# A change to a kernel

A Trainium2 kernel in raw Bass. Each change is traced through the code before it is run; then its result is given, and at the end why.

## The inputs

From the reference program:

~~~python
kernel_name = 'mk_xattn_ffn_d4_seqx_r8_ebc1c0'
~~~

The reference program's inputs, by name, type and shape:

~~~text
x: float32 [8, 128, 128]
ctx_1024: float32 [8, 128, 128]
L0_ffn_w_gate: float32 [512, 128]
L0_ffn_w_up: float32 [512, 128]
L0_ffn_w_down: float32 [128, 512]
L1_xattn_wq_w: float32 [128, 128]
L1_xattn_wq_b: float32 [128]
L1_xattn_wk_w: float32 [128, 128]
L1_xattn_wk_b: float32 [128]
L1_xattn_wv_w: float32 [128, 128]
L1_xattn_wv_b: float32 [128]
L1_xattn_proj_w: float32 [128, 128]
L1_xattn_proj_b: float32 [128]
L1_ffn_w_router: float32 [128, 8]
L1_ffn_w1: float32 [8, 128, 512]
L1_ffn_w2: float32 [8, 512, 128]
L1_ffn_bias: float32 [1, 1, 128]
L2_xattn_Wq: float32 [128, 128]
L2_xattn_bq: float32 [128]
L2_xattn_Wk: float32 [128, 128]
L2_xattn_bk: float32 [128]
L2_xattn_Wv: float32 [128, 128]
L2_xattn_bv: float32 [128]
L2_xattn_Wo: float32 [128, 128]
L2_xattn_bo: float32 [128]
L2_ffn_Wr: float32 [128, 8]
L2_ffn_br: float32 [8]
L2_ffn_W_up: float32 [4, 128, 341]
L2_ffn_b_up: float32 [4, 341]
L2_ffn_W_down: float32 [8, 341, 128]
L2_ffn_b_down: float32 [8, 128]
L3_xattn_Wq: float32 [128, 128]
L3_xattn_bq: float32 [128]
L3_xattn_Wk: float32 [128, 128]
L3_xattn_bk: float32 [128]
L3_xattn_Wv: float32 [128, 128]
L3_xattn_bv: float32 [128]
L3_xattn_Wo: float32 [128, 128]
L3_xattn_bo: float32 [128]
L3_xattn_temperature: float32 [16, 1, 1]
L3_ffn_Wg: float32 [128, 8]
L3_ffn_W1: float32 [8, 128, 512]
L3_ffn_b1: float32 [8, 512]
L3_ffn_W2: float32 [8, 512, 128]
L3_ffn_b2: float32 [8, 128]
~~~

## The kernel

This version passes the check below. Parts that the changes do not touch are left out, as marked.

~~~python
from contextlib import ExitStack
import concourse.bass as bass
from concourse import mybir
B = 8
P = 128
D = 128
NH = 16
DK = D // NH
NG = 4
GH = NH // NG
GW = GH * DK
NPART = P // GW
VW = DK + 1
F = 512
NC = F // P
# ... lines 16 to 20 left out
EGRP = 2
NEG = E // EGRP
F2 = int(D * 4 * (2.0 / 3.0))
NC2 = -(-F2 // P)
FC2 = -(-F2 // NC2)
FROWS2 = [min(FC2, F2 - c * FC2) for c in range(NC2)]
TOP_ATTN = 32
ROUNDS = TOP_ATTN // 8
U = 4
# ... lines 30 to 53 left out
MOE1 = dict(m_var=1, m_rstd=1, m_xn=1, m_xnT_ps=1, m_xnT=1, lg_ps=1, lg=1, lmax=1, lexp=1, cnt_ps=1, cnt=1, gates=1,
            h_ps=E, hT=E, y_ps=E, ym=E, xm=E + 1)
# ... lines 56 to 61 left out
LAYER = {"attn1": 0, "attn2": 1, "attn3": 2}
class Counts:
    def __init__(self):
        self.before, self.each, total = {}, {}, {}
# ... lines 66 to 74 left out
    def of(self, phase, what, b, n=1):
        return b * self.each[phase][what] + (self.before[phase][what] + n)
class Chain:
    def __init__(self, eng, sem):
        self.eng, self.sem, self.n, self.it, self.per = eng, sem, 0, None, 0
# ... lines 80 to 86 left out
        self.it, self.per, self.at0 = it, per, self.n
    def done(self, turns):
        assert self.n - self.at0 == self.per, f"{self.n - self.at0} marked in a turn, not {self.per}"
        self.n, self.it = self.at0 + self.per * turns, None
def build(nc, a, out):
    with ExitStack() as ctx:
        def sb(name, shape, dt=F32):
            return ctx.enter_context(nc.sbuf_tensor("sb_" + name, shape, dt))
        def sem(name):
            return ctx.enter_context(nc.semaphore(name))
        bank = [ctx.enter_context(nc.psum_tensor(f"bank{i}", [P, 512], F32)) for i in range(8)]
# ... lines 98 to 100 left out
        A_BANK, O_BANK = bank[6], bank[7]
        H_BANK, Y_BANK = bank[0:2], bank[4:6]
# ... lines 103 to 107 left out
        xnT_all = ctx_tok
        ctxT = sb("ctxT", [P, T])
        k_st = sb("k_st", [P, GH, NG, B, P], F32R)
# ... lines 111 to 150 left out
        p_sb = sb("p_sb", [P, NG, GH, P])
        pt_sb = sb("pt_sb", [P, 2, GH, P])
        rden = sb("rden", [P, 2, NH])
        on = sb("on", [P, 2, D])
# ... lines 155 to 161 left out
        probT = shared[0:E, 0:2, :].rearrange("p r k -> p (r k)")
# ... lines 163 to 178 left out
        hT = sb("hT", [P, 2, NC, P])
        hT3 = k_part[:, :, 0:F].bitcast(F32).rearrange("p a (c k) -> p a c k", c=NC)
        wbT = hT[:, :, :, :].rearrange("p a c k -> p (a c k)").bitcast(BF16)[:, 0:3 * 512]\
# ... lines 182 to 184 left out
        early = w2[:, :, :, :].rearrange("p e c d -> p (e c d)")
        w_raw = early[:, 0:12 * D].rearrange("p (m i) -> p m i", m=12)
        wb_raw = early[:, 12 * D:12 * D + 3 * 512].rearrange("p (m i) -> p m i", m=3)
        wr = sb("wr", [P, 3, E])
        b1_col = sb("b1_col", [P, E, NC])
        b2_sb = sb("b2_sb", [E, 2, D])
# ... lines 191 to 203 left out
        seen = sb("seen", [P, E])
        seen_b = sb("seen_b", [P, 2, E], BF16)
        fits = sb("fits", [P, 2, E])
        gates = sb("gates", [P, 2, E])
        gsum = sb("gsum", [P, 2, 3])
        gT = sb("gT", [E, 2, P])
# ... lines 210 to 215 stand in the diff
        lsum_all = sb("lsum_all", [P, B])
        rsum_all = sb("rsum_all", [P, B])
        prob = sb("prob", [P, B, E])
        gates_all = lg_all
        ec8 = sb("ec8", [E, 2, 8])
        ve_all = sb("ve_all", [P, B])
# ... lines 222 to 226 left out
        of = counts.of
        ld_x, ld_ctx, ld_w, ld_bit = sem("ld_x"), sem("ld_ctx"), sem("ld_w"), sem("ld_bit")
        ld_small, ld_moe1, ld_moe3, ld_ec = sem("ld_small"), sem("ld_moe1"), sem("ld_moe3"), sem("ld_ec")
# ... lines 230 to 234 left out
        v0_ready = sem("v0_ready")
        wsum_ready = sem("wsum_ready")
        wtot_ps = sem("wtot_ps")
        wb_ready = sem("wb_ready")
        wbT_ps = sem("wbT_ps")
        wbT_ready = sem("wbT_ready")
# ... lines 241 to 247 stand in the diff
        k_lower = sem("k_lower")
        k_split = sem("k_split")
        k_placed = sem("k_placed")
        v_ps = sem("v_ps")
        v_ready = sem("v_ready")
        lg_all_ready = sem("lg_all_ready")
# ... lines 254 to 258 left out
        probT_ready = sem("probT_ready")
# ... lines 260 to 267 left out
        def hold(eng, what, value):
            eng.wait_ge(what, value)
            if not isinstance(value, int):
                eng.sem_inc(held, 1)
        def batches(eng, step, lead, lag, own=None, marks=0):
# ... lines 273 to 275 left out
            with eng.Fori(0, middle) as it:
                if own:
                    own.turn(it, marks)
                for u in range(2):
                    step(it * 2 + (lag + u), (lag + u) % 2, lambda k: True)
            if own:
                own.done(middle)
            for b in range(lag + 2 * middle, B + lag):
                step(b, b % 2, lambda k: 0 <= b + k < B)
        def xb_of(b):
            return x_res[:, bass.ds(b, 1), :].rearrange("p b d -> p (b d)")
# ... lines 287 to 292 stand in the diff
        n_small = [0]
        @block.sync
        def _(sp):
            sp.dma_start(ctx_tok[:, :, :], a["ctx_1024"].rearrange("b p d -> p b d")).then_inc(ld_ctx, 16)
            sp.dma_start(x_res[:, :, :], a["x"].rearrange("b p d -> p b d")).then_inc(ld_x, 16)
            for i, name in enumerate(("L0_ffn_w_gate", "L0_ffn_w_up")):
                sp.dma_start(wb_raw[:, i, :].rearrange("p (c i) -> p c i", c=NC),
                             a[name].rearrange("(c p) i -> p c i", p=P)).then_inc(ld_bit, 16)
            sp.dma_start(wb_raw[:, 2, :], a["L0_ffn_w_down"]).then_inc(ld_bit, 16)
# ... lines 302 to 304 left out
            for i, name in enumerate(mats):
                sp.dma_start(w_raw[:, i, :], a[name]).then_inc(ld_w, 16)
            temp = a["L3_xattn_temperature"].rearrange("h a b -> (h a b)")
            sp.dma_start(temp_row[:, :], temp.partition_broadcast(P)).then_inc(ld_w, 16)
            def small(dst, src):
                sp.dma_start(dst, src, allow_slow_non_contiguous=True).then_inc(ld_small, 16)
# ... lines 311 to 314 left out
            for i, (q, k, v, o) in enumerate(names):
# ... lines 316 to 330 left out
            small(b2_sb[:, 0, :], a["L2_ffn_b_down"])
            small(b2_sb[:, 1, :], a["L3_ffn_b2"])
            for e in range(E):
                small(b1_col[:, e, :], a["L3_ffn_b1"][e].rearrange("(c p) -> p c", p=P))
            for g in range(NEG):
                for c, n in enumerate(FROWS2):
                    small(bu2[0:n, g, c:c + 1],
                          a["L2_ffn_b_up"][g, c * FC2:c * FC2 + n].rearrange("(f o) -> f o", o=1))
            def place_keys(i):
                for half in range(2):
                    sp.wait_ge(k_split, B * (i - 1) + HB * (half + 1))
                    sp.wait_ge(s["s_ps"], of(KEY_PHASES[i - 1], "s_ps", B - 1, NG))
                    for part in range(NPART):
                        for j in range(GH):
                            lo = GW * part + DK * j
                            sp.dma_start(
                                k_st[lo:lo + DK, j, :, HB * half:HB * (half + 1), :]
                                .rearrange("p g b k -> p g (b k)").bitcast(F32),
                                k_part[lo:lo + DK, :, HALF * half:HALF * (half + 1)].bitcast(F32)).then_inc(k_placed, 16)
            sp.wait_ge(ctxT_ready, 2)
            sp.wait_ge(w_ready, 3)
            sp.wait_ge(wb_ready, 1)
            for e in range(E):
                if e == 0:
                    sp.wait_ge(wbT_ps, 1)
                sp.dma_start(w1[:, e, :], a["L1_ffn_w1"][e]).then_inc(ld_moe1, 16)
                sp.dma_start(w2[:, e, :, :], a["L1_ffn_w2"][e].rearrange("(c p) d -> p c d", p=P)).then_inc(ld_moe1, 16)
            place_keys(2)
            sp.wait_ge(s["y_ps"], of("moe1", "y_ps", B - 1, E))
            sp.dma_start(wu2, a["L2_ffn_W_up"].rearrange("g d f -> d g f")).then_inc(ld_ec, 16)
# ... lines 361 to 367 stand in the diff
                sp.dma_start(w2[:, e, :, :], a["L3_ffn_W2"][e].rearrange("(c p) d -> p c d", p=P)).then_inc(ld_moe3, 16)
            for b in range(B):
                sp.wait_ge(s["x"], of("moe3", "x", b))
                sp.dma_start(out[b], x_res[:, b, :]).then_inc(stored, 16)
            sp.wait_ge(stored, 16 * B)
        SMALL = 16 * n_small[0]
        @block.gpsimd
        def _(pool):
# ... lines 376 to 393 left out
            def split_keys(i, b, p):
                part = k_part[:, :, bass.ds(b * P, P)]
                hold(pool, k_evac, b + (B * i + 1))
# ... lines 397 to 403 left out
                pool.tensor_tensor(part[rows], k_raw[rows, p, :, :], part[rows], ALU.subtract).then_inc(k_split, 1)
                pool.wait_ge(k_split, b + (B * (i - 1) + 1))
# ... lines 406 to 408 left out
            def bitffn(ph):
# ... lines 410 to 414 left out
                pool.wait_ge(k_placed, 1)
# ... lines 416 to 418 left out
            def split(ph, b, p):
                hold(pool, s["qb"], of(ph, "qb", b))
                if not (isinstance(b, int) and b < 2):
                    hold(pool, s["s_ps"], of(ph, "s_ps", b - 1, 0))
# ... lines 423 to 428 left out
            def bring_values(ph, b, p):
                if not (isinstance(b, int) and b < 2):
                    pool.wait_ge(s["pv"], of(ph, "pv", b - 1, 0))
                pool.tensor_copy(v_cur[:, p, :, 0:VW], v_aug[:, bass.ds(b, 1), :, :].rearrange("p b h v -> p (b h) v"))\
                    .then_inc(s["vc"], 1)
            def experts_and_attention(mo, at):
                def add_expert(b, p, e):
                    hold(pool, s["ym"], of(mo, "ym", b, e + 1))
                    hold(pool, s["xm"], of(mo, "xm", b, e + 1))
                    pool.tensor_tensor(xb_of(b), xb_of(b), ys[:, e % 2, :], ALU.add).then_inc(s["xm"], 1)
                def shift(b, g):
                    pool.wait_ge(s["topk"], of(at, "topk", b, g + 1))
                    if not (isinstance(b, int) and b == 0):
                        hold(pool, s["pt_ps"], of(at, "pt_ps", b, g + 1 - 4))
                    pool.tensor_tensor(p_sb[:, g, :, :], ss[:, g % 2, :, :],
# ... lines 444 to 446 left out
                def select(b, g):
                    pool.wait_ge(s["ex"], of(at, "ex", b, 2 * g + 2))
                    pool.tensor_tensor(p_sb[:, g, :, :], p_sb[:, g, :, :], sel[:, g % 2, :, :],
                                       ALU.subtract).then_inc(s["psel"], 1)
                def step(b, p, has):
                    for g in range(NG):
                        if g == 1 and has(3):
                            pool.wait_ge(s["m_var"], of(mo, "m_var", b + 3))
                            pool.tensor_tensor(m_rstd[:, :], m_ve[:, :], minus_half[:, :], ALU.pow).then_inc(s["m_rstd"], 1)
# ... lines 456 to 462 stand in the diff
                            shift(b1, g1)
                        if g == 3 and has(1):
                            split(at, b + 1, 1 - p)
                            if isinstance(b, int) and b < 0:
                                pool.wait_ge(v_ready, 4)
                            bring_values(at, b + 1, 1 - p)
                        if has(k1):
                            select(b1, g1)
                        if g == 0 and has(1):
                            add_expert(b + 1, 1 - p, E - 1)
                        if g == 0 and has(2):
                            hold(pool, s["m_xn"], of(mo, "m_xn", b + 2))
# ... lines 475 to 483 left out
            def attention(ph):
                layer = LAYER.get(ph)
# ... lines 486 to 491 left out
                if layer is None:
                    pool.wait_ge(v0_ready, 1)
                else:
                    pool.wait_ge(v_ready, 2 * (layer + 1))
# ... lines 496 to 507 left out
            pool.wait_ge(k_placed, 16 * PLACES * 2 + 1)
            with pool.Fori(0, B // 2) as it:
                for u in range(2):
                    split_keys(3, it * 2 + u, u)
            attention("attn3")
            with pool.Fori(0, B // U) as it:
                for u in range(U):
                    scale_of("moe3", it * U + u, u % 2)
        @block.tensor
# ... lines 517 to 522 stand in the diff
                for i in range(4):
                    ins = pe.transpose(bank[half][:, P * i:P * (i + 1)], ctx_tok[:, 4 * half + i, :], ident[:, :])
                ins.then_inc(tr_ps, 1)
            pe.wait_ge(ld_w, 16 * 13)
            for layer in range(3):
                for i in range(4):
                    ins = pe.transpose(bank[2 + layer][:, P * i:P * (i + 1)], w_raw[:, 4 * layer + i, :], ident[:, :])
                ins.then_inc(tr_ps, 1)
            def project_keys(i, b, to, used=None):
                if used is not None:
                    pe.wait_ge(k_evac, used)
                for g in range(NG):
                    w = id_rep[:, g, :, :] if i == 0 else wk_rep[:, i - 1, g, :, :]
                    ins = pe.matmul(to[:, P * g:P * (g + 1)], w.rearrange("p a f -> p (a f)"),
                                    ctxT[:, bass.ds(b * P, P)], start=True, stop=True)
                ins.then_inc(k_ps, 1)
# ... lines 539 to 545 left out
            def attention(ph):
                layer = LAYER.get(ph)
# ... lines 548 to 551 left out
                def front_q(b, p):
                    pe.wait_ge(s["xnT"], of(ph, "xnT", b))
                    for g in range(NG):
                        w = id_rep[:, g, :, :] if layer is None else wq_rep[:, layer, g, :, :]
# ... lines 556 to 558 left out
                def scores(b, p, g):
# ... lines 560 to 562 left out
                    pe.matmul(S_BANK[g % 2][:, :], q_st[:, p, P * g:P * (g + 1)],
                              k_st[:, :, g, bass.ds(b, 1), :].rearrange("p j b k -> p j (b k)"),
                              start=True, stop=True).then_inc(s["s_ps"], 1)
                def turn_weights(b, g):
                    pe.wait_ge(s["p"], of(ph, "p", b, g + 1))
                    pe.wait_ge(s["pt"], of(ph, "pt", b, g + 1 - 2))
                    for j in range(GH):
                        ins = pe.transpose(PT_BANK[g % 2][:, P * j:P * (j + 1)], p_sb[:, g, j, :], ident[:, :])
                    ins.then_inc(s["pt_ps"], 1)
                def products(b, p, g):
# ... lines 573 to 576 left out
                    for j in range(GH):
                        ins = pe.matmul(O_BANK[GW * j:GW * (j + 1), P * g:P * (g + 1)], v_cur[:, p, GH * g + j, :],
                                        pt_sb[:, g % 2, j, :], start=True, stop=True, tile_position=(0, GW * j))
                    ins.then_inc(s["pv"], 1)
                def turn_back(b):
                    pe.wait_ge(s["oT"], of(ph, "oT", b))
                    pe.wait_ge(s["on"], of(ph, "on", b, 0))
                    for g in range(NG):
                        ins = pe.transpose(W_BANK[:, P * g:P * (g + 1)], oT_sb[:, g, :], ident[:, :])
                    ins.then_inc(s["oq_ps"], 1)
                def turn_output(b, p):
                    pe.wait_ge(s["on"], of(ph, "on", b))
                    if not (isinstance(b, int) and b == 0):
                        pe.wait_ge(s["x"], of(ph, "x", b - 1))
                    pe.transpose(R_BANK[:, 0:P], on[:, p, :], ident[:, :]).then_inc(s["onT_ps"], 1)
                def project_output(b, p):
                    pe.wait_ge(s["onT"], of(ph, "onT", b))
                    pe.matmul(R_BANK[:, 0:D], onT[:, p, :], wo_T[:, layer, :], start=True, stop=True).then_inc(s["o_ps"], 1)
                def step(b, p, has):
                    for g in range(NG):
                        b2, g2, k2 = slot(b, g, 2)
                        if has(k2):
                            turn_weights(b2, g2)
                        if g < NG - 1 and has(0):
# ... lines 601 to 606 stand in the diff
                        if g == 1 and has(-2) and layer is not None:
                            turn_output(b - 2, p)
                        if g == 1 and has(2):
                            front_t(b + 2, p)
                        if g == 2 and has(-2) and layer is not None:
# ... lines 612 to 625 stand in the diff
                scores(0, 0, 0)
                batches(pe, step, LAG, LAG)
            def experts_and_attention(mo, at):
                layer = LAYER[at]
                def inner(b, p, e):
                    pe.wait_ge(s["hT"], of(mo, "hT", b, e + 1 - 2))
# ... lines 632 to 634 left out
                    ins.then_inc(s["h_ps"], 1)
                def outer(b, e):
                    pe.wait_ge(s["hT"], of(mo, "hT", b, e + 1))
                    pe.wait_ge(s["ym"], of(mo, "ym", b, e))
                    for c in range(NC):
                        ins = pe.matmul(Y_BANK[1][:, 0:D], hT[:, e % 2, c, :], w2[:, e, c, :],
                                        start=(c == 0), stop=(c == NC - 1))
                    ins.then_inc(s["y_ps"], 1)
                def step(b, p, has):
                    for g in range(NG):
                        if has(0):
# ... lines 646 to 648 left out
                            pe.matmul(S_BANK[0][:, :], q_st[:, p, P * g:P * (g + 1)],
                                      k_st[:, :, g, bass.ds(b, 1), :].rearrange("p j b k -> p j (b k)"),
                                      start=True, stop=True).then_inc(s["s_ps"], 1)
                        if isinstance(b, int) and b < -1:
                            unit = (b + LEAD) * NG + g
                            project_keys(2, unit, bank[7 * (unit % 2)], 2 * B + unit - 1 if unit >= 2 else None)
# ... lines 655 to 661 left out
                        if g == 2 and has(-1):
                            pe.wait_ge(s["oT"], of(at, "oT", b - 1))
                            if not (isinstance(b, int) and b == 1):
# ... lines 665 to 672 left out
                        if has(k2):
# ... lines 674 to 677 left out
                            for j in range(GH):
                                ins = pe.matmul(O_BANK[GW * j:GW * (j + 1), P * g2:P * (g2 + 1)],
# ... lines 680 to 688 left out
                        if g == 1 and has(3):
                            pe.wait_ge(s["m_xn"], of(mo, "m_xn", b + 3))
                            if b is not None and not (isinstance(b, int) and b == -LEAD):
# ... lines 692 to 712 left out
                        b1, g1, k1 = slot(b, g, 1)
                        if has(k1):
                            pe.wait_ge(s["psel"], of(at, "psel", b1, g1 + 1))
                            pe.wait_ge(s["pt"], of(at, "pt", b1, g1))
# ... lines 717 to 723 left out
                    if isinstance(b, int) and b == -1:
                        pe.wait_ge(k_evac, 3 * B)
                        pe.wait_ge(v_ready, 4)
                        pe.wait_ge(k_placed, 16 * PLACES * 2 * layer + 1)
# ... lines 728 to 732 left out
            def bitffn(ph):
# ... lines 734 to 742 left out
                def step(b, p, has):
# ... lines 744 to 747 left out
                    if has(0):
# ... lines 749 to 759 left out
                        for c in range(NC):
                            ins = pe.matmul(O_BANK[:, 0:D], hqT[:, p, P * c:P * (c + 1)], wbT[:, 2, P * c:P * (c + 1)],
# ... lines 762 to 768 left out
            def moe(ph):
                def front_t(b, p):
                    pe.wait_ge(s["xn"], of(ph, "xn", b))
                    if not (isinstance(b, int) and b == 0):
                        pe.wait_ge(s["gT"], of(ph, "gT", b - 1))
                    pe.transpose(A_BANK[:, 0:P], xn[:, p, :], ident[:, :]).then_inc(s["xnT_ps"], 1)
                def front_l(b, p):
                    pe.wait_ge(s["xnT"], of(ph, "xnT", b))
                    if not (isinstance(b, int) and b == 0):
                        pe.wait_ge(s["bias"], of(ph, "bias", b - 1))
                    pe.matmul(O_BANK[:, 0:E], xnT[:, p, :], wr[:, 2, :], start=True, stop=True).then_inc(s["lg_ps"], 1)
# ... lines 780 to 782 left out
                def outer_bias(b, p):
                    pe.wait_ge(s["gT"], of(ph, "gT", b))
                    pe.matmul(O_BANK[:, 0:D], gT[:, p, :], b2_sb[:, 1, :], start=True, stop=True).then_inc(s["b2_ps"], 1)
                def step(b, p, has):
                    for e in range(E):
                        if has(0):
# ... lines 789 to 792 left out
                            ins.then_inc(s["h_ps"], 1)
                        b3, e3 = (b, e - 3) if e >= 3 else (b - 1, e - 3 + E)
                        if has(0 if e >= 3 else -1):
                            pe.wait_ge(s["hT3"], of(ph, "hT3", b3, e3 + 1))
                            pe.wait_ge(s["acc"], of(ph, "acc", b3, e3 + 1 - 2))
                            for c in range(NC):
                                ins = pe.matmul(Y_BANK[e3 % 2][:, 0:D], hT3[:, e3 % 4, c, :], w2[:, e3, c, :],
                                                start=(c == 0), stop=(c == NC - 1))
                            ins.then_inc(s["y_ps"], 1)
# ... lines 802 to 814 left out
            def choose_tokens(ph):
                with pe.Fori(0, B // 2) as it:
                    for p in range(2):
                        b = it * 2 + p
                        pe.wait_ge(s["xn"], of(ph, "xn", b))
                        pe.transpose(PT_BANK[p][:, 0:P], xn[:, p, :], ident[:, :]).then_inc(s["xnT_ps"], 1)
                        pe.wait_ge(s["xnT"], of(ph, "xnT", b))
                        pe.matmul(bank[0][:, bass.ds(b * E, E)], xnT[:, p, :], wr[:, 1, :],
                                  start=True, stop=True).then_inc(s["lg_ps"], 1)
                pe.wait_ge(prob_ready, 1)
# ... lines 825 to 832 stand in the diff
                pe.wait_ge(taken_ready, 1)
                for b in range(B):
# ... lines 835 to 867 stand in the diff
                project_keys(0, b, bank[6 + b % 2], b - 1 if b >= 2 else None)
            pe.wait_ge(wsum_ready, 3)
            pe.wait_ge(const_ready, 4)
            pe.matmul(bank[5][:, 0:3], ones[:, :], wstat[:, 0, :], start=True, stop=True).then_inc(wtot_ps, 1)
            pe.wait_ge(wb_ready, 1)
            pe.wait_ge(ctxT_ready, 2)
            pe.wait_ge(w_ready, 3)
            for m in range(3):
                for c in range(NC):
                    ins = pe.transpose(halfword(bank[m])[:, P * c:P * (c + 1)], wb_q[:, m, P * c:P * (c + 1)], ident_b[:, :])
# ... lines 878 to 885 left out
            expert_choice("ec2")
# ... lines 887 to 889 left out
        def _(act):
            own = Chain(act, act_own)
            act.wait_ge(tr_ps, 1)
            act.copy(ctxT[:, 0:HALF], bank[0][:, :]).then_inc(ctxT_ready, 1)
            act.wait_ge(tr_ps, 2)
            act.copy(ctxT[:, HALF:T], bank[1][:, :]).then_inc(ctxT_ready, 1)
            def scale_keys(b):
                act.wait_ge(k0_split, b + 1)
                for j in range(GH // 2, GH):
# ... lines 899 to 917 stand in the diff
                    act.copy(k_raw[:, p, :, :].rearrange("p g k -> p (g k)"), bk[:, :]).then_inc(k_evac, 1)
                else:
                    for g in range(NG):
                        ins = act.activation(k_raw[:, p, g, :], bk[:, P * g:P * (g + 1)], ACT.Identity,
                                             bias=bk_rep[:, i - 1, g:g + 1])
                    ins.then_inc(k_evac, 1)
            for b in range(B):
                evacuate_keys(0, b, b % 2, bank[6 + b % 2])
# ... lines 926 to 932 left out
            for m in range(3):
                ins = act.copy(wbT[:, m, :], halfword(bank[m]))
            ins.then_inc(wbT_ready, 1)
            def attention(ph):
                layer = LAYER.get(ph)
                def front_t(b, p):
                    act.wait_ge(s["xnT_ps"], of(ph, "xnT_ps", b))
                    act.copy(xnT[:, p, :], A_BANK[:, 0:P]).then_inc(s["xnT"], 1)
                def front_q(b, p):
                    act.wait_ge(s["q_ps"], of(ph, "q_ps", b))
                    hold(act, s["qst"], of(ph, "qst", b, 0))
                    if layer is None:
                        act.copy(qb[:, :], A_BANK[:, :]).then_inc(s["qb"], 1)
                    else:
                        for g in range(NG):
                            ins = act.activation(qb[:, P * g:P * (g + 1)], A_BANK[:, P * g:P * (g + 1)], ACT.Identity,
                                                 bias=bq_rep[:, layer, g:g + 1])
                        ins.then_inc(s["qb"], 1)
                def weights(b, g):
                    act.wait_ge(s["sx"], of(ph, "sx", b, g + 1))
                    flat = p_sb[:, g, :, :].rearrange("p j k -> p (j k)")
                    act.activation(flat, flat, ACT.Exp, scale=C).then_inc(s["p"], 1)
                def copy_weights(b, g):
                    act.wait_ge(s["pt_ps"], of(ph, "pt_ps", b, g + 1))
                    hold(act, s["pv"], of(ph, "pv", b, g + 1 - 2))
                    act.copy(pt_sb[:, g % 2, :, :].rearrange("p j k -> p (j k)"), PT_BANK[g % 2][:, :]).then_inc(s["pt"], 1)
                def copy_products(b):
                    act.wait_ge(s["pv"], of(ph, "pv", b, NG))
                    hold(act, s["oq_ps"], of(ph, "oq_ps", b, 0))
                    act.copy(oT_sb[:, :, :].rearrange("p g q -> p (g q)"), O_BANK[:, :]).then_inc(s["oT"], 1)
                def step(b, p, has):
                    for g in range(NG):
# ... lines 965 to 971 left out
                        if g == 1 and has(-2) and layer is not None:
                            act.wait_ge(s["onT_ps"], of(ph, "onT_ps", b - 2))
                            act.copy(onT[:, p, :], R_BANK[:, 0:P]).then_inc(s["onT"], 1)
# ... lines 975 to 982 left out
            def experts_and_attention(mo, at):
                layer = LAYER[at]
                def gelu(b, e):
                    act.wait_ge(s["h_ps"], of(mo, "h_ps", b, e + 1))
                    hold(act, s["y_ps"], of(mo, "y_ps", b, e + 1 - 2))
                    act.activation(hT[:, e % 2, :, :].rearrange("p c k -> p (c k)"), H2_BANK[e % 2][:, :],
                                   ACT.Gelu_apprx_tanh).then_inc(s["hT"], 1)
                def weigh(b, p, e):
# ... lines 991 to 994 left out
                    act.activation(ys[:, e % 2, :], Y_BANK[1][:, 0:D], ACT.Copy, scale=gates[:, p, e:e + 1]).then_inc(s["ym"], 1)
                def step(b, p, has):
                    for g in range(NG):
                        if has(0):
                            act.wait_ge(s["s_ps"], of(at, "s_ps", b, g + 1))
                            hold(act, s["psel"], of(at, "psel", b, g + 1 - 2))
                            act.copy(ss[:, g % 2, :, :].rearrange("p j k -> p (j k)"), S_BANK[0][:, :]).then_inc(s["ss"], 1)
                        if isinstance(b, int) and b < -1:
                            unit = (b + LEAD) * NG + g
                            evacuate_keys(2, unit, unit % 2, bank[7 * (unit % 2)])
                        if g == 3 and has(3):
                            hold(act, s["cnt_ps"], of(mo, "cnt_ps", b + 3))
                            act.copy(cnt_sb[:, :], A_BANK[:, 64:64 + E]).then_inc(s["cnt"], 1)
                            hold(act, s["lmax"], of(mo, "lmax", b + 3))
                            act.activation(el[:, 1 - p, :], lrow[:, 1 - p, 0:E], ACT.Exp, bias=nlm[:, 1 - p, :],
                                           accum_out=esum[:, 1 - p, :]).then_inc(s["lexp"], 1)
                        b1, g1, k1 = slot(b, g, 1)
                        if has(k1):
                            flat = p_sb[:, g1, :, :].rearrange("p j k -> p (j k)")
                            act.wait_ge(s["sd"], of(at, "sd", b1, 2 * g1 + 1))
                            act.activation(flat, flat, ACT.Exp, scale=C).then_inc(s["ex"], 1)
                            flat = sel[:, g1 % 2, :, :].rearrange("p j k -> p (j k)")
                            act.wait_ge(s["sd"], of(at, "sd", b1, 2 * g1 + 2))
# ... lines 1018 to 1024 left out
                        if g == 1 and has(3):
                            act.wait_ge(s["m_xnT_ps"], of(mo, "m_xnT_ps", b + 3))
                            act.copy(m_xnT[:, 1 - p, :], A_BANK[:, 0:P]).then_inc(s["m_xnT"], 1)
                        if g == 2 and has(1):
                            act.wait_ge(s["xnT_ps"], of(at, "xnT_ps", b + 1))
                            act.copy(xnT[:, 1 - p, :], A_BANK[:, 0:P]).then_inc(s["xnT"], 1)
                        if g == 3 and has(-1):
                            act.wait_ge(s["onT_ps"], of(at, "onT_ps", b - 1))
                            act.copy(onT[:, 1 - p, :], W2_BANK[:, 0:P]).then_inc(s["onT"], 1)
# ... lines 1034 to 1036 left out
                        if g == 1 and has(3):
                            hold(act, s["lg_ps"], of(mo, "lg_ps", b + 3))
                            act.copy(lrow[:, 1 - p, 0:E], A_BANK[:, 0:E]).then_inc(s["lg"], 1)
                        if g == 2 and has(1):
                            act.wait_ge(s["q_ps"], of(at, "q_ps", b + 1))
                            hold(act, s["qst"], of(at, "qst", b + 1, 0))
                            for i in range(NG):
                                ins = act.activation(qb[:, P * i:P * (i + 1)], A_BANK[:, P * i:P * (i + 1)], ACT.Identity,
                                                     bias=bq_rep[:, layer, i:i + 1])
                            ins.then_inc(s["qb"], 1)
                        if has(k1):
                            act.wait_ge(s["pt_ps"], of(at, "pt_ps", b1, g1 + 1))
                            hold(act, s["pv"], of(at, "pv", b1, g1 + 1 - 2))
                            act.copy(pt_sb[:, g1 % 2, :, :].rearrange("p j k -> p (j k)"), PT_BANK[0][:, :])\
                               .then_inc(s["pt"], 1)
                        if g == 1 and has(-1):
                            act.wait_ge(s["pv"], of(at, "pv", b - 1, NG))
                            hold(act, s["oq_ps"], of(at, "oq_ps", b - 1, 0))
                            act.copy(oT_sb[:, :, :].rearrange("p g q -> p (g q)"), O_BANK[:, :]).then_inc(s["oT"], 1)
                batches(act, step, LEAD, 1)
            def bitffn(ph):
                def front(b, p):
                    act.wait_ge(s["xnT_ps"], of(ph, "xnT_ps", b))
                    act.copy(xqT[:, p, :], halfword(A_BANK)[:, 0:P]).then_inc(s["xnT"], 1)
                    act.wait_ge(s["gu_ps"], of(ph, "gu_ps", b))
                    act.activation(gate[:, p, :], S_BANK[2 * p][:, :], ACT.Silu, scale=deq[:, p, 0:1]).then_inc(s["gate"], 1)
                def step(b, p, has):
                    if has(1):
                        front(b + 1, 1 - p)
                    if has(0):
                        evacuate_keys(1, b, p, A_BANK)
# ... lines 1068 to 1074 stand in the diff
                def front_t(b, p):
                    act.wait_ge(s["xnT_ps"], of(ph, "xnT_ps", b))
                    act.copy(xnT[:, p, :], A_BANK[:, 0:P]).then_inc(s["xnT"], 1)
                def front_e(b, p):
                    act.wait_ge(s["lmax"], of(ph, "lmax", b))
                    act.activation(el[:, p, :], lrow[:, p, 0:E], ACT.Exp, bias=nlm[:, p, :],
                                   accum_out=esum[:, p, :]).then_inc(s["lexp"], 1)
                def copy_gates(b, p):
                    act.wait_ge(s["gT_ps"], of(ph, "gT_ps", b))
                    act.copy(gT[:, p, :], A_BANK[0:E, 0:P]).then_inc(s["gT"], 1)
                def step(b, p, has):
                    for e in range(E):
                        if has(0):
                            act.wait_ge(s["h_ps"], of(ph, "h_ps", b, e + 1))
                            if e >= 4 or not (isinstance(b, int) and b == 0):
                                hold(act, s["y_ps"], of(ph, "y_ps", b, e + 1 - 4))
                            for c in range(NC):
                                ins = act.activation(hT3[:, e % 4, c, :], S_BANK[e % 4][:, P * c:P * (c + 1)], ACT.Gelu,
                                                     bias=b1_col[:, e, c:c + 1])
# ... lines 1094 to 1103 left out
            def choose_tokens(ph):
                with act.Fori(0, B // 2) as it:
                    for p in range(2):
                        b = it * 2 + p
                        act.wait_ge(s["xnT_ps"], of(ph, "xnT_ps", b))
                        hold(act, s["lg_ps"], of(ph, "lg_ps", b, -1))
                        act.copy(xnT[:, p, :], PT_BANK[p][:, 0:P]).then_inc(xnT_two, 1)
                        act.copy(xnT_all[:, bass.ds(b, 1), :].rearrange("p b t -> p (b t)"),
                                 PT_BANK[p][:, 0:P]).then_inc(s["xnT"], 1)
                act.wait_ge(lg_all_ready, 1)
                act.activation(prob[:, :, :], lg_all[:, :, :], ACT.Exp).then_inc(lexp_all, 1)
                act.wait_ge(probT_ps, 1)
# ... lines 1116 to 1139 stand in the diff
            attention("attn1")
            experts_and_attention("moe1", "attn2")
            choose_tokens("ecr2")
            expert_choice("ec2")
            attention("attn3")
            moe("moe3")
        @block.vector
        def _(dve):
# ... lines 1148 to 1150 left out
            def need_alone(n):
                hold(dve, dve_own, own.value(n))
            def moments(ph, b, p, x_ready=None):
                if x_ready is not None:
                    hold(dve, *x_ready)
# ... lines 1156 to 1173 left out
            for b in range(B):
# ... lines 1175 to 1186 left out
                for j in range(GH // 2):
                    ins = dve.tensor_scalar(k_st[:, j, :, b, :], part, head_mask[:, j:j + 1], None, ALU.mult)
# ... lines 1189 to 1192 left out
            for layer in range(3):
                dve.wait_ge(tr_ps, 3 + layer)
                wt = bank[2 + layer][:, :].rearrange("p (m g f) -> p m g f", m=4, g=NG)
                for part in range(NPART):
                    if layer == 2:
                        scale = itemp_row[:, :].rearrange("p (g j o) -> p g j o", g=NG, o=1).to_broadcast([P, NG, GH, DK])
                        dve.tensor_tensor(wq_rep[:, layer, :, part, :].rearrange("p g (j d) -> p g j d", d=DK),
                                          wt[:, 0, :, :].rearrange("p g (j d) -> p g j d", d=DK), scale, ALU.mult)
                    else:
                        dve.tensor_copy(wq_rep[:, layer, :, part, :], wt[:, 0, :, :])
                    dve.tensor_copy(wk_rep[:, layer, :, part, :], wt[:, 1, :, :])
                dve.tensor_copy(wv_T[:, layer, :], bank[2 + layer][:, 2 * D:3 * D])
                dve.tensor_copy(wo_T[:, layer, :], bank[2 + layer][:, 3 * D:4 * D]).then_inc(w_ready, 1)
# ... lines 1206 to 1220 left out
            def values(i, banks=PT_BANK):
                for half in range(2):
                    dve.wait_ge(v_ps, 2 * (i - 1) + half + 1)
                    bias = bv_row[:, i - 1, :].rearrange("p (o h d) -> p o h d", o=1, h=NH)
# ... lines 1225 to 1236 left out
            def add(ph, b, p, bank_o):
                layer = LAYER.get(ph)
# ... lines 1239 to 1246 left out
            def attention(ph, before, marks):
                layer = LAYER.get(ph)
# ... lines 1249 to 1274 left out
            def experts_and_attention(mo, at, before, marks):
                layer = LAYER[at]
                def search(b, g, between):
# ... lines 1278 to 1295 left out
                    if b is not None:
                        need(taken[-1])
                        dve.sem_inc(s["topk"], 1)
# ... lines 1299 to 1438 left out
            def moe(ph, before, marks):
                def front_m(b, p):
# ... lines 1441 to 1448 left out
                    dve.sem_inc(s["lmax"], 1)
# ... lines 1450 to 1467 left out
                def add_bias(b):
                    dve.wait_ge(s["b2_ps"], of(ph, "b2_ps", b))
                    dve.tensor_tensor(xb_of(b), xb_of(b), O_BANK[:, 0:D], ALU.add).then_inc(s["bias"], 1)
                def add_expert(b, p, e):
                    hold(dve, s["y_ps"], of(ph, "y_ps", b, e + 1))
                    if e == 0:
                        dve.wait_ge(s["bias"], of(ph, "bias", b))
                    else:
                        dve.wait_ge(s["acc"], of(ph, "acc", b, e))
                    dve.scalar_tensor_tensor(xb_of(b), Y_BANK[e % 2][:, 0:D], gates[:, p, e:e + 1], xb_of(b),
                                             ALU.mult, ALU.add).then_inc(s["acc"], 1)
                def step(b, p, has):
                    for e in range(E):
                        if has(0 if e >= 3 else -1):
                            add_expert(*((b, p, e - 3) if e >= 3 else (b - 1, 1 - p, e - 3 + E)))
                        if e == 2 and has(-1):
                            dve.wait_ge(s["acc"], of(ph, "acc", b - 1, E))
                            dve.sem_inc(s["x"], 1)
# ... lines 1486 to 1504 left out
            def choose_tokens(ph, before):
# ... lines 1506 to 1535 left out
                dve.wait_ge(probT_ready, 1)
# ... lines 1537 to 1544 left out
                dve.sem_inc(taken_ready, 1)
                values(3)
                dve.wait_ge(taken_ready, 1)
                dve.tensor_tensor(probT, probT, takenT, ALU.mult).then_inc(gT_all_ready, 1)
# ... lines 1549 to 1551 left out
            def expert_choice(ph):
                dve.wait_ge(ec_gates, 1)
                with dve.Fori(0, B // U) as it:
                    own.turn(it, U * (1 + NEG))
                    for i in range(NEG * U):
                        u, g = i // NEG, i % NEG
                        b, p = it * U + u, u % 2
                        if g == 0:
                            dve.wait_ge(s["b2_ps"], of(ph, "b2_ps", b))
                            n = own.mark(dve.tensor_tensor(xb_of(b), xb_of(b), O_BANK[:, 0:D], ALU.add))
                        dve.wait_ge(s["y_ps"], of(ph, "y_ps", b, g + 1))
                        for e in range(EGRP):
# ... lines 1564 to 1572 left out
                            else:
                                ins.then_inc(s["acc"], 1)
                        if g == NEG - 1:
                            dve.wait_ge(s["acc"], of(ph, "acc", b, NEG))
                            dve.sem_inc(s["x"], 1)
# ... lines 1578 to 1616 left out
~~~

## The check

Each version is built for the chip and then run in the instruction-level simulator with its race detector on. The run must end, and the outputs must be finite and agree with the reference within bounds. A version can fail by a data race, a semaphore race, a deadlock, NaN or inf, wrong values, a read of memory that it has not written, or a refusal by the build. The simulator fills memory that was never written with NaN and refuses most reads of bytes that still belong to an earlier tile.

## Change 1, to the kernel above

~~~diff
--- before.py
+++ after.py
@@ -210,6 +210,8 @@
         wu2 = early[:, 0:NEG * F2].rearrange("p (g f) -> p g f", g=NEG)
         wd2 = w1[0:FC2, :, :].rearrange("p e f -> p (e f)")[:, 0:NC2 * E * D]\
             .rearrange("p (c e d) -> p c e d", c=NC2, e=E)
+        h_stage = (p_sb[:, :, :, :].rearrange("p g j k -> p (g j) k")[:, 0:NEG * NC2, :],
+                   early[:, 2048:2048 + NEG * NC2 * P].rearrange("p (i k) -> p i k", k=P))
         bu2 = sb("bu2", [P, NEG, NC2])
         lg_all = sb("lg_all", [P, B, E])
         lmax_all = sb("lmax_all", [P, B])
@@ -241,7 +243,8 @@
         k0_split = sem("k0_split")
         k0_masked = sem("k0_masked")
         k0_scaled = sem("k0_scaled")
-        k1_placed = sem("k1_placed")
+        k_masked = sem("k_masked")
+        h_moved = sem("h_moved0"), sem("h_moved1")
         k_ps = sem("k_ps")
         k_evac = sem("k_evac")
         k_upper = sem("k_upper")
@@ -287,6 +290,8 @@
         def slot(b, g, back):
             k = g - back
             return (b + k // NG if k // NG else b), k % NG, k // NG
+        def h_of(b, c):
+            return k_st[:, c, :, b, :].bitcast(F32)
         KEY_PHASES = ["attn0", "attn1", "attn2", "attn3"]
         PLACES = NPART * GH
         block = ctx.enter_context(nc.Block())
@@ -361,7 +366,10 @@
             for c, n in enumerate(FROWS2):
                 sp.dma_start(wd2[0:n, c, :, :],
                              a["L2_ffn_W_down"][:, c * FC2:c * FC2 + n, :].rearrange("e f d -> f e d")).then_inc(ld_ec, 16)
-            place_keys(3)
+            for b in range(B):
+                sp.wait_ge(s["hT"], of("ec2", "hT", b, NEG))
+                for c, n in enumerate(FROWS2):
+                    sp.dma_start(h_of(b, c)[0:n], h_stage[b % 2][0:n, NEG * c:NEG * (c + 1), :]).then_inc(h_moved[b % 2], 16)
             sp.wait_ge(s["y_ps"], of("ec2", "y_ps", B - 1, NEG))
             for e in range(E):
                 sp.dma_start(w1[:, e, :], a["L3_ffn_W1"][e]).then_inc(ld_moe3, 16)
@@ -456,7 +464,7 @@
                         if isinstance(b, int) and b < -1:
                             unit = (b + LEAD) * NG + g
                             if unit == 0:
-                                pool.wait_ge(k1_placed, B)
+                                pool.wait_ge(k_masked, B)
                             split_keys(2, unit, unit % 2)
                         b1, g1, k1 = slot(b, g, 1)
                         if has(k1):
@@ -517,6 +525,8 @@
         def _(pe):
             for what, n in FREE.items():
                 pe.sem_inc(s[what], n)
+            for p in range(2):
+                pe.sem_inc(h_moved[p], 1)
             pe.wait_ge(const_ready, 1)
             pe.wait_ge(ld_ctx, 16)
             for half in range(2):
@@ -601,6 +611,8 @@
                             scores(b, p, g + 1)
                         if g == NG - 1 and has(1):
                             scores(b + 1, 1 - p, 0)
+                        if g == 3 and has(-1):
+                            turn_back(b - 1)
                         b3, g3, k3 = slot(b, g, 3)
                         if has(k3):
                             products(b3, p if k3 == 0 else 1 - p, g3)
@@ -612,14 +624,12 @@
                             project_output(b - 2, p)
                         if g == 2 and has(2):
                             front_q(b + 2, p)
-                        if g == 3 and has(-1):
-                            turn_back(b - 1)
                 if layer is None:
                     pe.wait_ge(k0_masked, 2 * NG)
                     pe.wait_ge(k0_scaled, 2 * NG)
                     pe.sem_inc(k_placed, 1)
                 else:
-                    pe.wait_ge(*((k1_placed, B) if layer == 0 else (k_placed, 16 * PLACES * 2 * layer + 1)))
+                    pe.wait_ge(k_masked, B if layer == 0 else 2 * B)
                 for b in range(LAG):
                     front_t(b, b)
                     front_q(b, b)
@@ -825,8 +835,19 @@
                 for b in range(B):
                     ins = pe.transpose(bank[1 + b // HB][0:E, P * (b % HB):P * (b % HB + 1)], prob[:, b, :], ident[:, :])
                 ins.then_inc(probT_ps, 1)
-                for b in range(B):
-                    project_keys(3, b, bank[6 + b % 2], B * 3 + b - 1 if b >= 2 else None)
+                pe.wait_ge(ld_ec, 16 * (1 + NC2))
+                pe.wait_ge(probT_ready, 1)
+                with pe.Fori(0, B // 2) as it:
+                    for p in range(2):
+                        b = it * 2 + p
+                        for g in range(NEG):
+                            pe.wait_ge(s["hT"], of("ec2", "hT", b, g + 1 - 2))
+                            for c, n in enumerate(FROWS2):
+                                ins = pe.matmul(bank[g % 2][0:n, P * c:P * (c + 1)], wu2[:, g, FC2 * c:FC2 * c + n],
+                                                xnT_all[:, bass.ds(b, 1), :].rearrange("p b t -> p (b t)"),
+                                                start=True, stop=True)
+                            ins.then_inc(s["h_ps"], 1)
+                        project_keys(3, b, bank[6 + p], b + (B * 3 - 1))
                 pe.wait_ge(s["xnT"], of(ph, "xnT", B - 1))
                 project_values(3, PT_BANK)
                 pe.wait_ge(k_evac, B * 4)
@@ -835,33 +856,20 @@
                     ins = pe.transpose(bank[3][:, E * b:E * (b + 1)], takenT[:, P * b:P * (b + 1)], ident[0:E, 0:E])
                 ins.then_inc(taken_ps, 1)
             def expert_choice(ph):
-                pe.wait_ge(ld_ec, 16 * (1 + NC2))
-                with pe.Fori(0, B // U) as it:
-                    for i in range(NEG * U + 1):
-                        u, g = i // NEG, i % NEG
-                        b, p = it * U + u, u % 2
-                        if u < U:
-                            if g == 0:
-                                pe.wait_ge(s["gT"], of(ph, "gT", b))
-                                if u >= 1:
-                                    pe.wait_ge(s["acc"], of(ph, "acc", b - 1, 1))
-                                pe.matmul(O_BANK[:, 0:D], gT[:, p, :], b2_sb[:, 0, :], start=True,
-                                          stop=True).then_inc(s["b2_ps"], 1)
-                            pe.wait_ge(s["hT"], of(ph, "hT", b, g + 1 - 2))
-                            for c, n in enumerate(FROWS2):
-                                ins = pe.matmul(H_BANK[g % 2][0:n, P * c:P * (c + 1)], wu2[:, g, FC2 * c:FC2 * c + n],
-                                                xnT_all[:, bass.ds(b, 1), :].rearrange("p b t -> p (b t)"),
-                                                start=True, stop=True)
-                            ins.then_inc(s["h_ps"], 1)
-                        if i >= 1:
-                            b1, g1 = it * U + (i - 1) // NEG, (i - 1) % NEG
-                            pe.wait_ge(s["hT"], of(ph, "hT", b1, g1 + 1))
-                            pe.wait_ge(s["acc"], of(ph, "acc", b1, g1 + 1 - 2))
-                            for c, n in enumerate(FROWS2):
-                                ins = pe.matmul(Y_BANK[g1 % 2][:, 0:EGRP * D], hT[0:n, g1 % 2, c, :],
-                                                wd2[0:n, c, EGRP * g1:EGRP * (g1 + 1), :],
-                                                start=(c == 0), stop=(c == NC2 - 1))
-                            ins.then_inc(s["y_ps"], 1)
+                for p in range(2):
+                    pe.wait_ge(h_moved[p], 16 * NC2 * (B // 2) + 1)
+                for b in range(B):
+                    pe.wait_ge(s["gT"], of(ph, "gT", b))
+                    if b >= 1:
+                        pe.wait_ge(s["acc"], of(ph, "acc", b - 1, 1))
+                    pe.matmul(O_BANK[:, 0:D], gT[:, b % 2, :], b2_sb[:, 0, :], start=True, stop=True).then_inc(s["b2_ps"], 1)
+                    for g in range(NEG):
+                        pe.wait_ge(s["acc"], of(ph, "acc", b, g + 1 - 2))
+                        for c, n in enumerate(FROWS2):
+                            ins = pe.matmul(Y_BANK[g % 2][:, 0:EGRP * D], h_of(b, c)[0:n, g, :],
+                                            wd2[0:n, c, EGRP * g:EGRP * (g + 1), :],
+                                            start=(c == 0), stop=(c == NC2 - 1))
+                        ins.then_inc(s["y_ps"], 1)
             pe.wait_ge(ctxT_ready, 2)
             pe.wait_ge(const_ready, 2)
             for b in range(B):
@@ -899,19 +907,17 @@
                     ins = act.activation(k_st[:, j, :, b, :], k_part[:, :, P * b:P * (b + 1)], ACT.Copy,
                                          scale=head_mask[:, j:j + 1])
                 ins.then_inc(k0_scaled, 1)
-            def place_keys(b):
-                hold(act, k_split, b + 1)
+            def place_keys(i, b):
+                hold(act, k_split, b + (B * (i - 1) + 1))
                 for j in range(GH):
                     ins = act.activation(k_st[:, j, :, bass.ds(b, 1), :].rearrange("p g b k -> p (g b) k"),
                                          k_part[:, :, bass.ds(b * P, P)], ACT.Copy, scale=head_mask[:, j:j + 1])
-                ins.then_inc(k1_placed, 1)
+                ins.then_inc(k_masked, 1)
             def evacuate_keys(i, b, p, bk):
                 hold(act, k_ps, b + (B * i + 1))
-                if isinstance(b, int) and b < 2:
+                if isinstance(b, int) and b < 2 and i < 2:
                     if i == 1:
                         act.wait_ge(k0_split, B)
-                    elif i > 1:
-                        act.wait_ge(k_split, B * (i - 1) + b - 1)
                 else:
                     hold(act, *((k0_split, b - 1) if i == 0 else (k_split, b + (B * (i - 1) - 1))))
                 if i == 0:
@@ -1068,7 +1074,7 @@
                         act.wait_ge(s["hqT_ps"], of(ph, "hqT_ps", b))
                         act.copy(hqT[:, p, :], halfword(PT_BANK[p])).then_inc(s["hqT"], 1)
                     if has(-2):
-                        place_keys(b - 2)
+                        place_keys(1, b - 2)
                 front(0, 0)
                 batches(act, step, 2, 2)
             def moe(ph):
@@ -1116,24 +1122,30 @@
                 for half in range(2):
                     ins = act.copy(probT[:, HALF * half:HALF * (half + 1)], bank[1 + half][0:E, :])
                 ins.then_inc(probT_ready, 1)
-                for b in range(B):
-                    evacuate_keys(3, b, b % 2, bank[6 + b % 2])
+                with act.Fori(0, B // 2) as it:
+                    for p in range(2):
+                        b = it * 2 + p
+                        hold(act, h_moved[p], it * (16 * NC2) + 1)
+                        for g in range(NEG):
+                            hold(act, s["h_ps"], of("ec2", "h_ps", b, g + 1))
+                            for c, n in enumerate(FROWS2):
+                                ins = act.activation(h_stage[p][0:n, NEG * c + g, :], bank[g % 2][0:n, P * c:P * (c + 1)],
+                                                     ACT.Silu, bias=bu2[0:n, g, c:c + 1])
+                            ins.then_inc(s["hT"], 1)
+                        evacuate_keys(3, b, p, bank[6 + p])
             def expert_choice(ph):
                 act.wait_ge(gT_all_ready, 1)
-                with act.Fori(0, B // U) as it:
-                    for i in range(NEG * U):
-                        u, g = i // NEG, i % NEG
-                        b, p = it * U + u, u % 2
-                        if g == 0:
-                            if u >= 2:
-                                hold(act, s["b2_ps"], of(ph, "b2_ps", b - 2))
-                            act.copy(gT[:, p, :], probT[:, bass.ds(b * P, P)]).then_inc(s["gT"], 1)
-                        act.wait_ge(s["h_ps"], of(ph, "h_ps", b, g + 1))
-                        hold(act, s["y_ps"], of(ph, "y_ps", b, g + 1 - 2))
-                        for c, n in enumerate(FROWS2):
-                            ins = act.activation(hT[0:n, g % 2, c, :], H_BANK[g % 2][0:n, P * c:P * (c + 1)], ACT.Silu,
-                                                 bias=bu2[0:n, g, c:c + 1])
-                        ins.then_inc(s["hT"], 1)
+                for b in range(2):
+                    act.copy(gT[:, b, :], probT[:, P * b:P * (b + 1)]).then_inc(s["gT"], 1)
+                with act.Fori(0, (B - 2) // 2) as it:
+                    for p in range(2):
+                        b = it * 2 + p
+                        hold(act, s["y_ps"], of(ph, "y_ps", b, NEG))
+                        act.copy(gT[:, p, :], probT[:, bass.ds(b * P + 2 * P, P)]).then_inc(s["gT"], 1)
+                        place_keys(3, b)
+                for b in range(B - 2, B):
+                    act.wait_ge(s["y_ps"], of(ph, "y_ps", b, NEG))
+                    place_keys(3, b)
             attention("attn0")
             act.wait_ge(ld_small, SMALL)
             bitffn("bit0")
~~~

### Trace

1. The hunks, in order.
 - `h_stage`: two views of existing bytes, one in `p_sb`, one in `early` (`w2`) columns 2048 onward.
 - Semaphores: `k1_placed` becomes `k_masked`; the pair `h_moved` is new.
 - `h_of(b, c)`: a float32 view of `k_st[:, c, :, b, :]`.
 - SP: `place_keys(3)` is replaced by DMAs from `h_stage` to `h_of`.
 - Pool: renamed wait. PE: `h_moved[p]` is seeded with 1; `turn_back` moves up; the entry wait of `attention` changes.
 - PE `choose_tokens`: the up-projection (banks 0/1) is merged with `project_keys(3)` (banks 6/7). PE `expert_choice`: only bias and down-projection remain, on `O_BANK` and `Y_BANK`.
 - ACT: `place_keys(i, b)`, the guard in `evacuate_keys`, Silu into `h_stage`, new gT and key-placing loops.

2. Shapes. F2 = int(341.33) = 341, NC2 = 3, FC2 = 114, FROWS2 = [114, 114, 113]. `w_raw` and `wb_raw` take 3072 columns of `early`, 512·E wide, so E is at least 6. Does `h_stage` fit? With E = 8, NEG = 4. View 0 takes 12 of 16 blocks of `p_sb`. View 1 takes columns 2048 to 3584 of 4096, and `wu2` ends at 4·341 = 1364, so they are disjoint. `h_of(b, c)[0:n]` is [n, 4, 128] and the source slice `4c:4c+4` is [n, 4, 128]. c ≤ 2 stays below GH = 4. Block `NEG*c+g` lands at `h_of(b,c)[.., g, :]`, which is what PE reads. The indices agree.

3. Earlier users of the staged bytes. Could ACT overwrite `p_sb` while attn2 uses it, or `w2` while moe1 does? ACT first holds `s["h_ps"]` for ec2, and PE issues that after all its attn2 transposes and moe1 matmuls. The Trainium skill states that matmuls start and complete in program order. Pool's `p_sb` writes precede those transposes through `psel`. Closed. Aliases of `p_sb` or `early` in the left-out lines cannot be checked.

4. `k_st`. SP writes it after `sp.wait_ge(s["hT"], of("ec2", "hT", b, NEG))`. That count follows ec2 matmuls, which follow attn2's score reads on PE. Of its earlier writers, the `place_keys(2)` DMAs were awaited by attn2's entry on `k_placed`, and ACT's placings by attn1's entry on `k_masked`. No old reader or writer is left in flight.

5. `h_moved`. PE seeds 1. ACT at it=0 waits 1; at it=1 waits 49 = 1 + 3·16; at it=3 waits 145. PE finally waits 16·3·4+1 = 193. Can another batch's DMAs fill the count? Batches of one parity are separated: the DMAs of b+2 follow hT of b+2, which follows ACT's wait for b. Opposite parities have different semaphores. The Trainium skill warns that two in-flight DMAs sharing a semaphore can satisfy an intermediate value; here each wait needs the full sum of all three. The seeded 1 cannot be confused, because no DMA is issued before ACT passes it=0.

6. PE banks in `choose_tokens`. Bank 0 held the logits, and banks 1 and 2 the transposed probabilities. PE waits `prob_ready`, whose chain runs through `lg_all`, and the new `probT_ready` before the first ec2 matmul. For g: `hT` of g+1-2 gates reuse of bank g%2. At b=0, g=2 one Silu group must be done, the reader of bank 0. At b=1, g=0 the count 4-1 = 3 covers b=0, g=2, the last user of bank 0. `wu2` is awaited by 16·4 on `ld_ec`. `xnT_all` is complete because PE waited `s["xnT"]` for every batch, and ACT increments it on that copy.

7. Keys of layer 3. `project_keys(3, b, bank[6+p], b+23)`: b=0 needs 23, b=1 needs 24, b=2 needs 25, which is evacuation of b=0, the last user of bank 6. ACT's `k_split` hold is b + 15: b=0 waits 15, which is unit 14, the last user of `k_raw` slot 0. The guard's `i < 2` sends i=2, b<2 to 7+b, equal to the removed `B*(i-1)+b-1`. Counts hold.

8. Does the merged loop cycle? PE for b needs hT of earlier groups and k_evac of b-2; ACT for b needs h_ps of b, h_moved of b-2, and k_split of b-2; SP needs hT of b-2; Pool needs k_evac of b-2 and the finished `k_placed` 16·PLACES·2+1. Each chain points backwards, so nothing waits on itself.

9. `expert_choice`. PE waits both `h_moved` to 193, then bias in bank 7, whose key use ended with `pe.wait_ge(k_evac, B * 4)`. `acc` of b-1, 1 shows DVE read the previous bias. `Y_BANK[g%2]` waits acc g-1, the reader two groups back. ACT seeds gT 0 and 1, then for b = 0..5 waits y_ps(b, 4) and writes gT of b+2 into slot p; the bias matmul of b completed before. Total gT increments 8, as PE waits for.

10. ACT `place_keys(3, b)` overwrites `k_st` for batch b. Its PE readers ended at y_ps(b, 4), its DMA writes were awaited by PE before. `k_split` hold is b + 17, the split of that batch in layer 3. `k_masked` goes 8, then 16; attn1 waits 8, attn3 waits 16, and attn2 does not go through that function. Pool's wait at 8 is met by bit0's eight placings.

11. Reuse afterwards. Moe3 weights overwrite `w1`/`w2` after SP waits y_ps of ec2's end, which follows PE's 193 waits, so staging reads are over. `p_sb` writes in attn3 follow scores, later still on PE. `hT3` overwrites `k_part` from ACT after ACT's own placing reads, which PE's wait for `k_masked` 16 at attn3's entry covers; ACT then waits for PE's later increments.

12. `turn_back(b-1)` at g=3 now precedes `products(b, 0)`. Does its `oT` wait need that product? `pv(b-1, 4)` comes from `products(b-1, 3)` at g=2 of the same step. `on` of b-2 rests on oq_ps from the previous step. `scores(b+1)` is still issued ahead. `products(b, 0)` overwrites `O_BANK`, so it already had to follow oT(b-1); its waits are left out, but no new backward edge appears.

13. Operands: Silu reads PSUM into SBUF with a [n,1] bias, awaited through `SMALL`; float32 stationary and moving operands match; DMAs touch SBUF only; two extra semaphores. No fault was found. The riskiest access is the DMA into `k_st` through `h_of`, closed by SP's hT wait before it and PE's 193 waits after it. The forecast is a pass, with remaining doubt in left-out aliases.

Verdict before the run: it passes the check (chance of passing: 82 in 100).

### Result

The version passed the check.

## Why change 1 passed

A near version failed with a semaphore race:

~~~text
SemaphoreRace: Activation (I-7360) waits for semaphore $181 h_moved >= 97, which can be met by SP (I-205) (incremented it to 65), SP (I-206) (incremented it to 81), SP (I-207) (incremented it to 97) and also by SP (I-207) (incremented it to 97), SP (I-209) (incremented it to 113), SP (I-210) (incremented it to 129): on hardware the wait may pass after either.
~~~

From that version to this one:

~~~diff
--- before.py
+++ after.py
@@ -245,5 +245,5 @@
         k0_scaled = sem("k0_scaled")
         k_masked = sem("k_masked")
-        h_moved = sem("h_moved")
+        h_moved = sem("h_moved0"), sem("h_moved1")
         k_ps = sem("k_ps")
         k_evac = sem("k_evac")
@@ -370,5 +370,5 @@
                 sp.wait_ge(s["hT"], of("ec2", "hT", b, NEG))
                 for c, n in enumerate(FROWS2):
-                    sp.dma_start(h_of(b, c)[0:n], h_stage[b % 2][0:n, NEG * c:NEG * (c + 1), :]).then_inc(h_moved, 16)
+                    sp.dma_start(h_of(b, c)[0:n], h_stage[b % 2][0:n, NEG * c:NEG * (c + 1), :]).then_inc(h_moved[b % 2], 16)
             sp.wait_ge(s["y_ps"], of("ec2", "y_ps", B - 1, NEG))
             for e in range(E):
@@ -526,5 +526,6 @@
             for what, n in FREE.items():
                 pe.sem_inc(s[what], n)
-            pe.sem_inc(h_moved, 16 * NC2 + 1)
+            for p in range(2):
+                pe.sem_inc(h_moved[p], 1)
             pe.wait_ge(const_ready, 1)
             pe.wait_ge(ld_ctx, 16)
@@ -856,5 +857,6 @@
                 ins.then_inc(taken_ps, 1)
             def expert_choice(ph):
-                pe.wait_ge(h_moved, 16 * NC2 * (B + 1) + 1)
+                for p in range(2):
+                    pe.wait_ge(h_moved[p], 16 * NC2 * (B // 2) + 1)
                 for b in range(B):
                     pe.wait_ge(s["gT"], of(ph, "gT", b))
@@ -1124,5 +1126,5 @@
                     for p in range(2):
                         b = it * 2 + p
-                        hold(act, h_moved, b * (16 * NC2) + 1)
+                        hold(act, h_moved[p], it * (16 * NC2) + 1)
                         for g in range(NEG):
                             hold(act, s["h_ps"], of("ec2", "h_ps", b, g + 1))
~~~

The place that could most easily break is the reuse of `h_stage[p]`: ACT refills a slot that SP's three DMAs of batch b-2 may still be reading.

In the near version one `h_moved`, seeded with 49, served both slots, and ACT held at `b * (16 * NC2) + 1`. For b=2 that is 97, meant as 49 plus the 48 of batch 0. Batch 1's stage needed only 49, which the seed met, so its DMAs could fly beside batch 0's. The message shows 97 met by I-205, I-206 and I-207, or by I-207, I-209 and I-210; the last two, counted to 113 and 129, lie past the 97 that batch 0's three DMAs reach, so they are batch 1's.

Now `.then_inc(h_moved[b % 2], 16)` counts each slot apart, and `hold(act, h_moved[p], it * (16 * NC2) + 1)` asks 49 of slot 0 at b=2. Batch 2's DMAs follow `hT` of batch 2, which follows that hold, so only batch 0's three can supply the 48. The final 193 on each semaphore is likewise a full sum.

The deciding rule is in the message, and the Trainium skill's DMA page agrees: two DMAs in flight on one semaphore can fill an intermediate count; the page's advice is one semaphore per in-flight slot. The near version on a chip is not run; by that page its wait could pass early and the stage be overwritten mid-read.

The trace in hindsight. The forecast was right. Step 5 decided it: it separated batches of one parity through `hT` and ACT's hold, and its 1, 49, 145 and 193 recount correctly.

Step 2 took E = 8 from a lower bound. Step 3's aliases of `p_sb` and `early`, step 6's chain to `prob_ready`, step 9's order of DVE's bias read before `acc`, and step 12's waits of `products` and the writer of `on` rest on left-out lines. The pass settles these doubts for the simulator's run.

To carry over. When DMAs drain a double-buffered stage, check whether DMAs of both slots can be in flight on one semaphore whose intermediate value releases a slot; with one semaphore per slot, check that the increments of the next DMAs on it are ordered after the wait, or after the increments that the wait counts.
